# A change to a kernel

A Trainium2 kernel in Tile. Each change is traced through the code before it is run; then its result is given, and at the end why.

## The kernel

This version passes the check below.

~~~python
from collections import deque
from contextlib import ExitStack
import concourse.bass as bass
import concourse.tile as tile
from concourse import mybir
from concourse._compat import with_exitstack
from concourse.masks import make_identity
F32 = mybir.dt.float32
I32 = mybir.dt.int32
U32 = mybir.dt.uint32
AF = mybir.ActivationFunctionType
ALU = mybir.AluOpType
AX = mybir.AxisListType
PSUM = bass.MemoryType.PSUM
DRAM = bass.MemoryType.DRAM
P = 128
S = 512
D = 1024
NH = 16
DH = 64
NE = 16
F = 512
NS = S // P
NC = D // P
NFC = F // P
LN_EPS = 1e-5
HEAD_EPS = 1e-6
NEG = -1e30
LOWEST = -3e38
LAST = 3
SLOTS = 5
@with_exitstack
def flamingo_layer(
    ctx: ExitStack,
    tc: tile.TileContext,
    x: bass.AP,
    ctx_in: bass.AP,
    g_xattn: bass.AP,
    g_ffn: bass.AP,
    wi: bass.AP,
    bi: bass.AP,
    wf: bass.AP,
    bf: bass.AP,
    ln_scale: bass.AP,
    router_w: bass.AP,
    gate_w: bass.AP,
    up_w: bass.AP,
    down_w: bass.AP,
    sh_gate_w: bass.AP,
    sh_up_w: bass.AP,
    sh_down_w: bass.AP,
    out: bass.AP,
):
    nc = tc.nc
    B = x.shape[0]
    T = B * S
    NT = T // P
    NJ = 2 * T // P + NE - 1
    out_rows = out.rearrange("b s d -> (b s) d")
    def bcast(ap: bass.AP, axis: int, n: int) -> bass.AP:
        ap = ap.unsqueeze(axis)
        shape = list(ap.shape)
        shape[axis] = n
        return ap.to_broadcast(shape)
    const = ctx.enter_context(tc.tile_pool(name="const", bufs=1))
    dram = ctx.enter_context(tc.tile_pool(name="dram", bufs=1, space=DRAM))
    ident = const.tile([P, P], F32, name="ident")
    make_identity(nc, ident)
    mhalf = const.tile([P, NH], F32, name="mhalf")
    nc.gpsimd.memset(mhalf, -0.5)
    gates_t = const.tile([P, 2], F32, name="gates_t")
    nc.sync.dma_start(gates_t[:, 0:1], g_xattn.unsqueeze(0).to_broadcast([P, 1]))
    nc.sync.dma_start(gates_t[:, 1:2], g_ffn.unsqueeze(0).to_broadcast([P, 1]))
    tg = const.tile([P, 2], F32, name="tg")
    nc.scalar.activation(tg, gates_t, AF.Tanh)
    tgx, tgf = tg[:, 0:1], tg[:, 1:2]
    logits = const.tile([P, NT, NE], F32, name="logits")
    mean2 = const.tile([P, NT], F32, name="mean2")
    rstd2 = const.tile([P, NT], F32, name="rstd2")
    x1_d = [dram.tile([P, D], F32, name=f"x1_d{i}") for i in range(NT)]
    base_d = [dram.tile([P, D], F32, name=f"base_d{i}") for i in range(NT)]
    yT_d = [dram.tile([P, NC * P], F32, name=f"yT_d{i}") for i in range(NT)]
    y_d = dram.tile([T, D], F32, name="y_d")
    nm_d = [dram.tile([NH, P], F32, name=f"nm_d{i}") for i in range(NT)]
    e_d = [dram.tile([NH, P], F32, name=f"e_d{i}") for i in range(NT)]
    routed_d = dram.tile([NJ * P, D], F32, name="routed_d")
    def inverse_deviation(pool, mv, eps: float, shape, out_ap=None):
        ve = pool.tile(shape, F32, tag="ve", name="ve")
        nc.gpsimd.tensor_scalar(ve, mv, eps, None, ALU.add)
        if out_ap is None:
            out_ap = pool.tile(shape, F32, tag="rstd", name="rstd")
        nc.gpsimd.tensor_tensor(out_ap, ve, mhalf[:, : shape[1]], ALU.pow)
        return out_ap
    def row_stats(pool, row):
        st = pool.tile([P, 2, 6], F32, tag="bst", name="bst")
        for k in range(2):
            nc.vector.bn_stats(st[:, k, :], row[:, k * 512 : (k + 1) * 512])
        mv = pool.tile([P, 2], F32, tag="bmv", name="bmv")
        nc.vector.bn_aggr(mv, st.rearrange("p a b -> p (a b)"))
        return mv
    ps = ctx.enter_context(tc.tile_pool(name="ps", bufs=2, space=PSUM))
    rs = ctx.enter_context(tc.tile_pool(name="rs", bufs=1))
    class Unit:
        def __init__(self, run, load=None):
            self.run, self.load = run, load
        def ready(self):
            if self.load is not None:
                self.load()
                self.load = None
    units: deque[Unit] = deque()
    def fill(n: int = 1):
        for _ in range(n):
            if not units:
                return
            unit = units.popleft()
            unit.ready()
            for k in range(min(2, len(units))):
                units[k].ready()
            unit.run()
    def shared_pair(pool, j: int, gate_up, down, store):
        st: dict = {}
        def load_y():
            st["yT"] = pool.tile([P, NC, 2 * P], F32, tag="yT2", name="yT2", bufs=2)
            for t in range(2):
                nc.sync.dma_start(
                    st["yT"][:, :, t * P : (t + 1) * P],
                    yT_d[2 * j + t].rearrange("p (c t) -> p c t", t=P),
                )
        def load_chunk(k: int):
            if k == 0:
                load_y()
            st[k] = gate_up(k)
        def chunk(k: int):
            if k == 0:
                st["hT"] = pool.tile([P, 2 * NFC, 2 * P], F32, tag="hT2", name="hT2", bufs=1)
            wg, wu = st.pop(k)
            pg = ps.tile([P, 2, 2 * P], F32, tag="g", name="pgu")
            for n, w in enumerate((wg, wu)):
                for c in range(NC):
                    nc.tensor.matmul(
                        pg[:, n, :], lhsT=w[:, c, :], rhs=st["yT"][:, c, :],
                        start=(c == 0), stop=(c == NC - 1),
                    )
            act = pool.tile([P, 2 * P], F32, tag="act", name="act", bufs=2)
            nc.scalar.activation(act, pg[:, 0, :], AF.Silu)
            nc.vector.tensor_mul(st["hT"][:, k, :], act, pg[:, 1, :])
        def load_row(t: int):
            st["row", t] = pool.tile([P, D], F32, tag="base", name="base", bufs=2)
            nc.sync.dma_start(st["row", t], x1_d[2 * j + t])
        def project_down(t: int, half: int):
            cols = slice(half * 512, (half + 1) * 512)
            po = ps.tile([P, 512], F32, tag="o", name="pso")
            for k in range(2 * NFC):
                nc.tensor.matmul(
                    po, lhsT=st["hT"][:, k, t * P : (t + 1) * P], rhs=down(k)[:, cols],
                    start=(k == 0), stop=(k == 2 * NFC - 1),
                )
            row = st["row", t]
            nc.vector.scalar_tensor_tensor(row[:, cols], po, tgf, row[:, cols], ALU.mult, ALU.add)
            if half == 1:
                store(2 * j + t, row)
        us = [Unit(lambda k=k: chunk(k), lambda k=k: load_chunk(k)) for k in range(2 * NFC)]
        for t in range(2):
            us.append(Unit(lambda t=t: project_down(t, 0), lambda t=t: load_row(t)))
            us.append(Unit(lambda t=t: project_down(t, 1)))
        return us
    early = ExitStack()
    sh = early.enter_context(tc.tile_pool(name="sh", bufs=1, side="right"))
    sh_down = sh.tile([P, 2 * NFC, D], F32, name="sh_down")
    def stream(k: int):
        cols = slice(k * P, (k + 1) * P)
        wg = sh.tile([P, NC, P], F32, tag="swg", name="swg", bufs=2)
        nc.sync.dma_start(wg, sh_gate_w[:, cols].rearrange("(c p) f -> p c f", p=P))
        wu = sh.tile([P, NC, P], F32, tag="swu", name="swu", bufs=2)
        nc.sync.dma_start(wu, sh_up_w[:, cols].rearrange("(c p) f -> p c f", p=P))
        return wg, wu
    def keep_base(i: int, row):
        nc.sync.dma_start(base_d[i], row)
    with ExitStack() as actx:
        ac = actx.enter_context(tc.tile_pool(name="ac", bufs=1))
        wk = actx.enter_context(tc.tile_pool(name="wk", bufs=2))
        sm = actx.enter_context(tc.tile_pool(name="sm", bufs=3))
        gt = actx.enter_context(tc.tile_pool(name="gt", bufs=2))
        class Tok:
            pass
        toks: dict[int, Tok] = {}
        def load_x(i: int):
            q = toks[i] = Tok()
            b, c = i // NS, i % NS
            q.x = wk.tile([P, D], F32, tag="x", name="x_sb", bufs=3)
            nc.sync.dma_start(q.x, x[b, c * P : (c + 1) * P, :])
        def load_kv(i: int):
            q, b, c = toks[i], i // NS, i % NS
            q.kv = wk.tile([P, D], F32, tag="kv", name="kv")
            nc.sync.dma_start(q.kv, ctx_in[b, c * P : (c + 1) * P, :])
        load_x(0)
        load_kv(0)
        setup = ExitStack()
        su = setup.enter_context(tc.tile_pool(name="su", bufs=1, side="right"))
        w3 = su.tile([P, 3 * NC, 32], F32, name="w3")
        nc.sync.dma_start(w3[:, :, 0:NH], wi.rearrange("(c p) h -> p c h", p=P))
        nc.sync.dma_start(w3[:, :, NH:], wf.rearrange("(c p) h -> p c h", p=P))
        wgt = ac.tile([P, 2 * NC, 32], F32, name="wgt")
        nc.vector.tensor_copy(wgt[:, 0:NC, :], w3[:, 0:NC, :])
        nc.vector.tensor_add(wgt[:, NC:, :], w3[:, NC : 2 * NC, :], w3[:, 2 * NC :, :])
        bias_i = ac.tile([NH, 1], F32, name="bias_i")
        bias_f = ac.tile([NH, 1], F32, name="bias_f")
        nc.sync.dma_start(bias_i, bi.unsqueeze(1))
        nc.sync.dma_start(bias_f, bf.unsqueeze(1))
        ones = ac.tile([NH, P], F32, name="ones")
        nc.gpsimd.memset(ones, 1.0)
        lnsc = ac.tile([P, D], F32, name="lnsc")
        nc.sync.dma_start(lnsc, ln_scale.unsqueeze(0).to_broadcast([P, D]))
        nc.vector.tensor_scalar(lnsc, lnsc, tgx, None, ALU.mult)
        rw = su.tile([NE, D], F32, name="rw")
        nc.sync.dma_start(rw, router_w)
        rwT = ac.tile([P, NC, 32], F32, name="rwT")
        nc.vector.memset(rwT, 0.0)
        prw = ps.tile([P, NC, NE], F32, tag="tr", name="prw")
        for c in range(NC):
            nc.tensor.transpose(prw[:, c, :], rw[:, c * P : (c + 1) * P], ident[:NE, :NE])
        nc.scalar.copy(rwT[:, :, 0:NE], prw)
        sums = ac.tile([P, 48], F32, name="sums")
        nc.vector.memset(sums, 0.0)
        groups = ident.rearrange("p (g j) -> p j g", j=32)
        nc.vector.reduce_sum(sums[:, 0:NH], groups[:, 0:NH, :], AX.X)
        nc.vector.reduce_sum(sums[:, 32:48], groups[:, NH:, :], AX.X)
        setup.close()
        vs = [ac.tile([P, NH, DH + 1], F32, name=f"v{k}") for k in range(2)]
        for v in vs:
            nc.gpsimd.memset(v[:, :, DH : DH + 1], 1.0)
        state = ac.tile([P, NH // 2, DH + 1], F32, name="state")
        def transposed(dst, src_of, copies):
            for half in range(2):
                pt = ps.tile([P, 4, P], F32, tag="tr", name="pt")
                for k in range(4):
                    nc.tensor.transpose(pt[:, k, :], src_of(half * 4 + k), ident)
                copies[half](dst[:, half * 4 : half * 4 + 4, :], pt)
        def in_groups(w, moving, n):
            pp = ps.tile([P, P], F32, tag="tr", name="pp")
            for c in range(n):
                nc.tensor.matmul(
                    pp[c % 4 * 32 : (c % 4 + 1) * 32, :], lhsT=w[:, c, :], rhs=moving(c),
                    start=(c < 4), stop=(c >= n - 4),
                )
            parts = gt.tile([P, P], F32, tag="parts", name="parts")
            nc.scalar.copy(parts, pp)
            return parts
        def normed(row, mean, rstd):
            o = wk.tile([P, D], F32, tag="row", name="row", bufs=2)
            nc.vector.tensor_scalar(o, row, mean, rstd, ALU.subtract, ALU.mult)
            return o
        def prep_norm(i: int):
            q = toks[i]
            mv = row_stats(sm, q.x)
            rstd = inverse_deviation(sm, mv[:, 1:2], LN_EPS, [P, 1])
            q.xn = normed(q.x, mv[:, 0:1], rstd)
        def prep_values(i: int):
            q = toks[i]
            q.v = vs[i % 2]
            heads = q.kv.rearrange("p (h d) -> p h d", d=DH)
            mean = sm.tile([P, NH], F32, tag="vmean", name="vmean")
            nc.vector.reduce_sum(mean, heads, AX.X)
            nc.vector.scalar_tensor_tensor(
                q.v[:, :, 0:DH], bcast(mean, 2, DH), -1.0 / DH, heads, ALU.mult, ALU.add
            )
        def prep_queries(i: int):
            q = toks[i]
            q.qT = wk.tile([P, NC, P], F32, tag="qT", name="qT")
            transposed(q.qT, lambda c: q.xn[:, c * P : (c + 1) * P], [nc.scalar.copy] * 2)
        def prep_keys(i: int):
            q = toks[i]
            q.kT = wk.tile([P, NC, P], F32, tag="kT", name="kT")
            transposed(q.kT, lambda c: q.kv[:, c * P : (c + 1) * P], [nc.vector.tensor_copy] * 2)
        def prep_gates(i: int):
            q, last, first = toks[i], i % NS == NS - 1, i % NS == 0
            parts = in_groups(wgt, lambda c: (q.qT if c < NC else q.kT)[:, c % NC, :], 2 * NC)
            pg = ps.tile([48, P], F32, tag="tr", name="pg")
            nc.tensor.matmul(pg, lhsT=sums, rhs=parts, start=True, stop=True)
            def row(name, bufs=2):
                return gt.tile([NH, P], F32, tag=name, name=name, bufs=bufs)
            f, a = row("f"), row("a")
            nc.scalar.copy(f, pg[32:48, :])
            nc.vector.tensor_scalar(a, pg[0:NH, :], bias_i, None, ALU.add)
            nc.vector.tensor_scalar(f, f, bias_f, None, ALU.add)
            z, u, lnu, eq = (row(n, 1) for n in ("z", "u", "lnu", "eq"))
            nc.vector.scalar_tensor_tensor(z, f, -1.0, f, ALU.mult, ALU.min)
            nc.scalar.activation(z, z, AF.Exp)
            nc.vector.tensor_scalar(u, z, 1.0, None, ALU.add)
            nc.scalar.activation(lnu, u, AF.Ln)
            nc.vector.tensor_scalar(u, u, -1.0, None, ALU.add)
            nc.vector.tensor_scalar(eq, u, 0.0, None, ALU.is_equal)
            nc.vector.tensor_add(u, u, eq)
            nc.vector.reciprocal(u, u)
            nc.vector.tensor_mul(u, u, z)
            nc.vector.tensor_mul(lnu, lnu, u)
            nc.vector.tensor_mul(eq, eq, z)
            nc.vector.tensor_add(lnu, lnu, eq)
            nc.vector.scalar_tensor_tensor(f, f, 0.0, lnu, ALU.min, ALU.subtract)
            q.cum, q.m = row("cum"), row("m")
            before = None if first else toks[i - 1]
            nc.vector.tensor_tensor_scan(
                q.cum, ones, f, 0.0 if first else before.cum[:, P - 1 : P], ALU.mult, ALU.add
            )
            nc.vector.tensor_sub(a, a, q.cum)
            nc.vector.tensor_tensor_scan(
                q.m, a, a, LOWEST if first else before.m[:, P - 1 : P], ALU.max, ALU.max
            )
            nm = row("nm")
            nc.vector.tensor_scalar(nm, q.m, -1.0, None, ALU.mult)
            nc.sync.dma_start(nm_d[i], nm)
            q.d = wk.tile([P, NH, P], F32, tag="d", name="d")
            nc.sync.dma_start(q.d, nm_d[i].unsqueeze(0).to_broadcast([P, NH, P]))
            if not first:
                e = row("e")
                nc.scalar.activation(e, q.m, AF.Exp, bias=before.m[:, P - 1 : P], scale=-1.0)
                nc.sync.dma_start(e_d[i], e)
                q.eb = wk.tile([P, NC, P], F32, tag="eb", name="eb")
                for hh in range(2):
                    nc.sync.dma_start(
                        q.eb[hh * DH : (hh + 1) * DH, :, :],
                        e_d[i].rearrange("(c a) s -> a c s", a=2)[hh]
                        .unsqueeze(0).to_broadcast([DH, NC, P]),
                    )
            en = row("en")
            nc.vector.tensor_add(en, q.cum, q.m)
            nc.scalar.activation(en, en, AF.Exp, scale=-1.0)
            q.gates = [a, en]
            if not last:
                w = row("w")
                nc.scalar.activation(w, a, AF.Exp, bias=nm[:, P - 1 : P])
                q.gates.append(w)
        def prep_columns(i: int):
            q, last, first = toks[i], i % NS == NS - 1, i % NS == 0
            n = len(q.gates)
            pc = ps.tile([P, 3, NH], F32, tag="tr", name="pc")
            for k, g in enumerate(q.gates):
                nc.tensor.transpose(pc[:, k, :], g, ident[:NH, :NH])
            q.cols = sm.tile([P, 3, NH], F32, tag="cols", name="cols", bufs=2)
            nc.vector.tensor_copy(q.cols[:, 0:n, :], pc[:, 0:n, :])
            if not first:
                q.decay = sm.tile([P, NC], F32, tag="decay", name="decay", bufs=2)
                nc.gpsimd.tensor_copy(q.decay, q.eb[:, :, P - 1])
                nc.vector.scalar_tensor_tensor(
                    q.eb, q.eb, DH**-0.5, q.qT, ALU.mult, ALU.mult
                )
            if not last:
                q.wv = wk.tile([P, NH, DH + 1], F32, tag="wv", name="wv", bufs=1)
                nc.gpsimd.tensor_tensor(
                    q.wv, q.v, bcast(q.cols[:, 2, :], 2, DH + 1), ALU.mult
                )
            nc.gpsimd.affine_select(
                out=q.d, in_=q.d, compare_op=ALU.is_ge, fill=NEG, base=0,
                pattern=[[0, NH], [1, P]], channel_multiplier=-1,
            )
        def prep_weights(i: int, g: int):
            q = toks[i]
            for h in range(8 * g, 8 * g + 8):
                nc.scalar.activation(q.d[:, h, :], q.d[:, h, :], AF.Exp, bias=q.cols[:, 0, h : h + 1])
        def scores(i: int, g: int):
            q = toks[i]
            banks = [ps.tile([P, 4, P], F32, tag="a", name="psc") for _ in range(2)]
            for k in range(8):
                h = 8 * g + k
                lanes = slice((h % 2) * DH, (h % 2 + 1) * DH)
                nc.tensor.matmul(
                    banks[h % 2][:, k // 2, :], lhsT=q.kT[lanes, h // 2, :],
                    rhs=q.qT[lanes, h // 2, :], start=True, stop=True,
                )
            d = q.d.rearrange("p (h a) s -> p a h s", a=2)
            for hh in range(2):
                half = d[:, hh, 4 * g : 4 * g + 4, :]
                nc.vector.scalar_tensor_tensor(half, banks[hh], DH**-0.5, half, ALU.mult, ALU.mult)
        def values(i: int, g: int):
            q, first = toks[i], i % NS == 0
            if g == 0:
                q.u = wk.tile([P, NH, DH + 1], F32, tag="u", name="u_sb", bufs=1)
                q.sq = wk.tile([P, NH, DH], F32, tag="sq", name="sq", bufs=1)
            banks = [ps.tile([P, 4, DH + 1], F32, tag="o", name="pav") for _ in range(2)]
            if not first:
                for k in range(4):
                    for hh in range(2):
                        lanes = slice(hh * DH, (hh + 1) * DH)
                        nc.tensor.matmul(
                            banks[hh][:, k, :], lhsT=q.eb[lanes, 4 * g + k, :],
                            rhs=state[lanes, 4 * g + k, :], start=(k == 0), stop=False,
                        )
            for hh in range(2):
                for k in range(4):
                    h = 8 * g + 2 * k + hh
                    nc.tensor.matmul(
                        banks[hh][:, k, :], lhsT=q.d[:, h, :], rhs=q.v[:, h, :], start=first, stop=first or k == 3
                    )
                out = q.u.rearrange("p (k a) e -> p a k e", a=2)[:, hh, 4 * g : 4 * g + 4, :]
                nc.scalar.copy(out, banks[hh])
                out = q.sq.rearrange("p (k a) e -> p a k e", a=2)[:, hh, 4 * g : 4 * g + 4, :]
                nc.scalar.activation(out, banks[hh][:, :, 0:DH], AF.Square)
        def grow(i: int):
            q, first = toks[i], i % NS == 0
            if not first:
                nc.gpsimd.tensor_tensor(state, state, bcast(q.decay, 2, DH + 1), ALU.mult)
            for g in range(2):
                pst = ps.tile([P, 4, DH + 1], F32, tag="o", name="pst")
                for k in range(4):
                    for hh in range(2):
                        h = 8 * g + 2 * k + hh
                        nc.tensor.matmul(
                            pst[hh * DH : (hh + 1) * DH, k, :], lhsT=q.kv[:, h * DH : (h + 1) * DH],
                            rhs=q.wv[:, h, :], start=True, stop=True,
                        )
                s = state[:, 4 * g : 4 * g + 4, :]
                if first:
                    nc.vector.tensor_copy(s, pst)
                else:
                    nc.vector.tensor_tensor(s, s, pst, ALU.add)
        def head_scale(i: int):
            q = toks[i]
            nrm = sm.tile([P, NH], F32, tag="nrm", name="nrm")
            sums = q.u[:, :, DH : DH + 1].rearrange("p h o -> p (h o)")
            nc.vector.scalar_tensor_tensor(nrm, sums, -1.0, sums, ALU.mult, ALU.max)
            nc.vector.tensor_max(nrm, nrm, q.cols[:, 1, :])
            nc.vector.tensor_scalar(nrm, nrm, HEAD_EPS, None, ALU.add)
            nc.vector.scalar_tensor_tensor(nrm, nrm, HEAD_EPS, nrm, ALU.mult, ALU.mult)
            var = sm.tile([P, NH], F32, tag="var", name="var")
            nc.vector.reduce_sum(var, q.sq, AX.X)
            nc.vector.scalar_tensor_tensor(var, var, 1.0 / DH, nrm, ALU.mult, ALU.add)
            q.scale = sm.tile([P, NH], F32, tag="hrstd", name="hrstd")
            nc.gpsimd.tensor_tensor(q.scale, var, mhalf, ALU.pow)
        def head_norm(i: int):
            q = toks[i]
            hv = q.u[:, :, 0:DH]
            nc.vector.tensor_tensor(hv, hv, bcast(q.scale, 2, DH), ALU.mult)
            nc.vector.tensor_tensor(hv, hv, lnsc.rearrange("p (h d) -> p h d", d=DH), ALU.mult)
            xs = q.x.rearrange("p (h d) -> p h d", d=DH)
            nc.vector.tensor_tensor(xs, xs, hv, ALU.add)
        def finish_rows(i: int):
            q = toks[i]
            nc.sync.dma_start(x1_d[i], q.x)
            mv = row_stats(sm, q.x)
            rstd = inverse_deviation(sm, mv[:, 1:2], LN_EPS, [P, 1])
            q.y = normed(q.x, mv[:, 0:1], rstd)
            nc.sync.dma_start(y_d[i * P : (i + 1) * P, :], q.y)
        def finish_route(i: int):
            q = toks[i]
            yT = wk.tile([P, NC, P], F32, tag="yT", name="yT", bufs=1)
            transposed(
                yT, lambda c: q.y[:, c * P : (c + 1) * P], [nc.scalar.copy, nc.vector.tensor_copy]
            )
            nc.sync.dma_start(yT_d[i], yT.rearrange("p c t -> p (c t)"))
            parts = in_groups(rwT, lambda c: yT[:, c, :], NC)
            pl = ps.tile([P, NE], F32, tag="tr", name="pl")
            nc.tensor.matmul(pl, lhsT=parts, rhs=sums[:, 0:NE], start=True, stop=True)
            nc.vector.tensor_copy(logits[:, i, :], pl)
            if i % 2 == 1 and i // 2 < NT // 2 - LAST:
                units.extend(shared_pair(sh, i // 2, stream, lambda k: sh_down[:, k, :], keep_base))
        load_x(1)
        load_kv(1)
        prep_norm(0)
        prep_queries(0)
        prep_keys(0)
        prep_gates(0)
        prep_values(0)
        prep_columns(0)
        prep_norm(1)
        prep_weights(0, 0)
        prep_weights(0, 1)
        nc.sync.dma_start(sh_down, sh_down_w.rearrange("(c p) d -> p c d", p=P))
        for i in range(NT):
            nxt, last = i + 1 < NT, i % NS == NS - 1
            if nxt:
                prep_queries(i + 1)
                prep_keys(i + 1)
            scores(i, 0)
            if i > 0:
                head_norm(i - 1)
            fill()
            if nxt:
                prep_gates(i + 1)
            scores(i, 1)
            if i > 0:
                finish_rows(i - 1)
            if i + 2 < NT:
                load_x(i + 2)
            fill()
            values(i, 0)
            if nxt:
                prep_values(i + 1)
            fill()
            values(i, 1)
            head_scale(i)
            if not last:
                grow(i)
            if i + 2 < NT:
                load_kv(i + 2)
            if nxt:
                prep_columns(i + 1)
                prep_weights(i + 1, 0)
            fill()
            if i > 0:
                finish_route(i - 1)
            if nxt:
                prep_weights(i + 1, 1)
            if i + 2 < NT:
                prep_norm(i + 2)
            fill(SLOTS - 4)
        head_norm(NT - 1)
        finish_rows(NT - 1)
        fill()
        finish_route(NT - 1)
    wts = ctx.enter_context(tc.tile_pool(name="wts", bufs=2))
    loaded = []
    def weights(gate: bass.AP, up: bass.AP):
        wg = wts.tile([P, NC, F], F32, tag="wg", name="wg")
        wu = wts.tile([P, NC, F], F32, tag="wu", name="wu")
        nc.sync.dma_start(wg, gate)
        loaded.append(nc.sync.dma_start(wu, up).ins)
        return wg, wu
    slot_i = rs.tile([P, 2, NT], I32, name="slot_i")
    wtop = rs.tile([P, 2, NT], F32, name="wtop")
    tok_i = rs.tile([P, NJ], I32, name="tok_i")
    exp_i = rs.tile([1, NJ], I32, name="exp_i")
    def routing():
        with tc.tile_pool(name="rt", bufs=1, side="right") as rt:
            _routing(rt)
    def _routing(rt):
        def big(name, tag=None):
            return rt.tile([P, NT, NE], F32, tag=tag or name, name=name)
        def iota(name, n, base, step, mult):
            t = rt.tile([P, n], I32, tag="iota_i", name=name + "_i")
            nc.gpsimd.iota(t, pattern=[[step, n]], base=base, channel_multiplier=mult)
            o = rt.tile([P, n], F32, name=name)
            nc.gpsimd.tensor_copy(o, t)
            return o
        col_e = iota("col_e", NE, 0, 1, 0)
        col_p = iota("col_p", P, 0, 1, 0)
        col_j = iota("col_j", NJ, 0, 1, 0)
        col_full = iota("col_full", NT, 0, P, 0)
        tokid = iota("tokid", NT, 0, P, 1)
        ones_p = rt.tile([P, P], F32, name="ones_p")
        nc.gpsimd.memset(ones_p, 1.0)
        before = rt.tile([P, P], F32, name="before")
        nc.gpsimd.affine_select(
            out=before, in_=ones_p, compare_op=ALU.is_gt, fill=0.0, base=0,
            pattern=[[1, P]], channel_multiplier=-1,
        )
        ones_l = rt.tile([P, max(NT, NE)], F32, name="ones_l")
        nc.gpsimd.memset(ones_l, 1.0)
        prob = big("prob")
        red = rt.tile([P, NT], F32, name="red")
        nc.vector.reduce_max(red, logits, AX.X)
        nc.vector.tensor_tensor(prob, logits, bcast(red, 2, NE), ALU.subtract)
        nc.scalar.activation(prob, prob, AF.Exp)
        nc.vector.reduce_sum(red, prob, AX.X)
        nc.vector.reciprocal(red, red)
        nc.vector.tensor_tensor(prob, prob, bcast(red, 2, NE), ALU.mult)
        top = rt.tile([P, NT, 8], F32, name="top")
        top_at = rt.tile([P, NT, 8], U32, name="top_at")
        for i in range(NT):
            nc.vector.max(top[:, i, :], prob[:, i, :])
            nc.vector.max_index(top_at[:, i, :], top[:, i, :], prob[:, i, :])
        at = rt.tile([P, 2, NT], F32, name="at")
        nc.vector.tensor_copy(at, top_at[:, :, 0:2].rearrange("p i k -> p k i"))
        nc.vector.reduce_sum(red, top[:, :, 0:2], AX.X)
        nc.vector.reciprocal(red, red)
        nc.vector.tensor_scalar(red, red, tgf, None, ALU.mult)
        nc.vector.tensor_tensor(
            wtop, top[:, :, 0:2].rearrange("p i k -> p k i"), bcast(red, 1, 2), ALU.mult
        )
        hot = []
        for k in range(2):
            o = big(f"hot{k}")
            nc.vector.tensor_tensor(o, bcast(col_e, 1, NT), bcast(at[:, k, :], 2, NE), ALU.is_equal)
            hot.append(o)
        both = big("both", tag="prob")
        nc.vector.tensor_add(both, hot[0], hot[1])
        pin = ps.tile([P, NT, NE], F32, tag="tr", name="pin")
        nc.tensor.matmul(pin.rearrange("p i e -> p (i e)"), lhsT=before, rhs=both.rearrange("p i e -> p (i e)"), start=True, stop=True)
        ptot = ps.tile([P, NT, NE], F32, tag="tr", name="ptot")
        nc.tensor.matmul(ptot.rearrange("p i e -> p (i e)"), lhsT=ones_p, rhs=both.rearrange("p i e -> p (i e)"), start=True, stop=True)
        tots = rt.tile([P, NE, NT], F32, name="tots")
        nc.vector.tensor_copy(tots, ptot.rearrange("p i e -> p e i"))
        upto = rt.tile([P, NE, NT], F32, name="upto")
        for e in range(NE):
            nc.vector.tensor_tensor_scan(upto[:, e, :], ones_l[:, :NT], tots[:, e, :], 0.0, ALU.mult, ALU.add)
        full = rt.tile([P, NE, NT], F32, tag="full", name="full")
        count = upto[:, :, NT - 1 : NT].rearrange("p e o -> p (e o)")
        nc.vector.tensor_tensor(full, bcast(count, 2, NT), bcast(col_full, 1, NE), ALU.is_gt)
        ntile = rt.tile([P, NE], F32, name="ntile")
        nc.vector.reduce_sum(ntile, full, AX.X)
        end = rt.tile([P, NE], F32, name="end")
        nc.vector.tensor_tensor_scan(end, ones_l[:, :NE], ntile, 0.0, ALU.mult, ALU.add)
        start = rt.tile([P, NE], F32, name="start")
        nc.vector.tensor_sub(start, end, ntile)
        nc.vector.tensor_scalar(start, start, float(P), None, ALU.mult)
        nc.vector.tensor_sub(upto, upto, tots)
        nc.vector.tensor_tensor(upto, upto, bcast(start, 2, NT), ALU.add)
        pos = big("pos")
        nc.vector.tensor_tensor(pos, pin, upto.rearrange("p e i -> p i e"), ALU.add)
        slot = rt.tile([P, 2, NT], F32, name="slot")
        for k in range(2):
            nc.vector.tensor_mul(hot[k], hot[k], pos)
            nc.vector.reduce_sum(slot[:, k, :], hot[k], AX.X)
        nc.vector.tensor_copy(slot_i, slot)
        past = rt.tile([1, NJ, NE], F32, name="past")
        nc.vector.tensor_tensor(past, bcast(end[0:1, :], 1, NJ), bcast(col_j[0:1, :], 2, NE), ALU.is_le)
        expert = rt.tile([1, NJ], F32, name="expert")
        nc.vector.reduce_sum(expert, past, AX.X)
        nc.vector.tensor_scalar(expert, expert, float(NE - 1), None, ALU.min)
        nc.vector.tensor_copy(exp_i, expert)
        hi_i = rt.tile([P, 2, NT], I32, name="hi_i")
        lo_i = rt.tile([P, 2, NT], I32, name="lo_i")
        nc.vector.tensor_scalar(hi_i, slot_i, 7, None, ALU.arith_shift_right)
        nc.vector.tensor_scalar(lo_i, slot_i, P - 1, None, ALU.bitwise_and)
        hi = rt.tile([P, 2, NT], F32, name="hi")
        lo = rt.tile([P, 2, NT], F32, name="lo")
        nc.vector.tensor_copy(hi, hi_i)
        nc.vector.tensor_copy(lo, lo_i)
        ptok = ps.tile([P, NJ], F32, tag="tr", name="ptok")
        for n in range(2 * NT):
            k, i = n // NT, n % NT
            place = rt.tile([P, P], F32, tag="place", name="place", bufs=3)
            nc.vector.tensor_scalar(place, col_p, lo[:, k, i : i + 1], None, ALU.is_equal)
            which = rt.tile([P, NJ], F32, tag="which", name="which", bufs=3)
            nc.vector.tensor_scalar(
                which, col_j, hi[:, k, i : i + 1], tokid[:, i : i + 1], ALU.is_equal, ALU.mult
            )
            nc.tensor.matmul(ptok, lhsT=place, rhs=which, start=(n == 0), stop=(n == 2 * NT - 1))
        nc.vector.tensor_copy(tok_i, ptok)
    routing()
    fill(len(units))
    early.close()
    mv_ = ctx.enter_context(tc.tile_pool(name="moe", bufs=2))
    wtd = ctx.enter_context(tc.tile_pool(name="wtd", bufs=2))
    def weights_down(down: bass.AP):
        wd = wtd.tile([P, NFC, D], F32, tag="wd", name="wd")
        loaded.append(nc.sync.dma_start(wd, down).ins)
        return wd
    def rows_transposed(row):
        xT = mv_.tile([P, NC, P], F32, tag="xT", name="xT")
        for half in range(2):
            pt = ps.tile([P, 4, P], F32, tag="tr", name="ptx")
            for k in range(4):
                c = half * 4 + k
                nc.tensor.transpose(pt[:, k, :], row[:, c * P : (c + 1) * P], ident)
            nc.scalar.copy(xT[:, half * 4 : half * 4 + 4, :], pt)
        return xT
    def hidden(xT, wg, wu):
        pg = ps.tile([P, F], F32, tag="g", name="pgate")
        pu = ps.tile([P, F], F32, tag="a", name="pup")
        for c in range(NC):
            nc.tensor.matmul(pg, lhsT=xT[:, c, :], rhs=wg[:, c, :], start=(c == 0), stop=(c == NC - 1))
            nc.tensor.matmul(pu, lhsT=xT[:, c, :], rhs=wu[:, c, :], start=(c == 0), stop=(c == NC - 1))
        hid = mv_.tile([P, F], F32, tag="hid", name="hid", bufs=2)
        nc.scalar.activation(hid, pg, AF.Silu)
        nc.vector.tensor_mul(hid, hid, pu)
        return hid
    def project(hid, wd, out):
        pt = ps.tile([P, NFC, P], F32, tag="tr", name="pth")
        for c in range(NFC):
            nc.tensor.transpose(pt[:, c, :], hid[:, c * P : (c + 1) * P], ident)
        hT = mv_.tile([P, NFC, P], F32, tag="hT", name="hT")
        nc.vector.tensor_copy(hT, pt)
        for half in range(2):
            cols = slice(half * 512, (half + 1) * 512)
            po = ps.tile([P, 512], F32, tag="o", name="po")
            for c in range(NFC):
                nc.tensor.matmul(
                    po, lhsT=hT[:, c, :], rhs=wd[:, c, cols], start=(c == 0), stop=(c == NFC - 1)
                )
            out(half, cols, po)
    def expert_of(j: int):
        with tc.issue_after(loaded[-1]):
            return nc.sync.value_load(exp_i[0:1, j : j + 1], min_val=0, max_val=NE - 1)
    def expert_weights(j: int):
        if loaded:
            e = bass.ds(expert_of(j), 1)
        else:
            e = bass.ds(nc.sync.value_load(exp_i[0:1, j : j + 1], min_val=0, max_val=NE - 1), 1)
        return weights(
            gate_w[e].rearrange("o (c p) f -> p (o c) f", p=P),
            up_w[e].rearrange("o (c p) f -> p (o c) f", p=P),
        )
    def expert_down(j: int):
        return weights_down(down_w[bass.ds(expert_of(j), 1)].rearrange("o (c p) d -> p (o c) d", p=P))
    def gathered(src, index):
        t = mv_.tile([P, D], F32, tag="gat", name="gat", bufs=4)
        nc.gpsimd.indirect_dma_start(
            out=t, out_offset=None, in_=src[:], in_offset=bass.IndirectOffsetOnAxis(ap=index, axis=0)
        )
        return t
    gat = {j: gathered(y_d, tok_i[:, j : j + 1]) for j in range(2)}
    wgu = {j: expert_weights(j) for j in range(2)}
    wdn = {0: expert_down(0)}
    xTs = {0: rows_transposed(gat.pop(0))}
    hids = {}
    for j in range(NJ + 1):
        if j + 2 < NJ:
            gat[j + 2] = gathered(y_d, tok_i[:, j + 2 : j + 3])
        if j + 1 < NJ:
            xTs[j + 1] = rows_transposed(gat.pop(j + 1))
        if j < NJ:
            hids[j] = hidden(xTs.pop(j), *wgu.pop(j))
        if j >= 1:
            yo = mv_.tile([P, D], F32, tag="yo", name="yo")
            def evict(half, cols, po, yo=yo):
                (nc.scalar.copy if half == 0 else nc.vector.tensor_copy)(yo[:, cols], po)
            project(hids.pop(j - 1), wdn.pop(j - 1), evict)
            nc.scalar.dma_start(routed_d[(j - 1) * P : j * P, :], yo)
        if j + 2 < NJ:
            wgu[j + 2] = expert_weights(j + 2)
        if 1 <= j + 1 < NJ:
            wdn[j + 1] = expert_down(j + 1)
    def combine(i: int, row=None):
        if row is None:
            row = mv_.tile([P, D], F32, tag="sum", name="sum", bufs=3)
            nc.sync.dma_start(row, base_d[i])
        for k in range(2):
            r = gathered(routed_d, slot_i[:, k, i : i + 1])
            nc.vector.scalar_tensor_tensor(row, r, wtop[:, k, i : i + 1], row, ALU.mult, ALU.add)
        nc.scalar.dma_start(out_rows[i * P : (i + 1) * P, :], row)
    halves = []
    for k in range(2):
        cols = slice(k * F, (k + 1) * F)
        wg, wu = weights(
            sh_gate_w[:, cols].rearrange("(c p) f -> p c f", p=P),
            sh_up_w[:, cols].rearrange("(c p) f -> p c f", p=P),
        )
        halves.append((wg, wu, weights_down(sh_down_w[cols, :].rearrange("(c p) d -> p c d", p=P))))
    def held(k: int):
        wg, wu, _ = halves[k // NFC]
        cols = slice(k % NFC * P, (k % NFC + 1) * P)
        return wg[:, :, cols], wu[:, :, cols]
    for j in range(NT // 2 - LAST, NT // 2):
        units.extend(shared_pair(mv_, j, held, lambda k: halves[k // NFC][2][:, k % NFC, :], combine))
    todo = deque(range(NT - 2 * LAST))
    n = len(units)
    while units:
        fill()
        while todo and len(todo) > len(units) * (NT - 2 * LAST) // n:
            combine(todo.popleft())
_INS = [
    "x", "ctx_2048", "g_xattn", "g_ffn",
    "L0_xattn_Wi", "L0_xattn_bi", "L0_xattn_Wf", "L0_xattn_bf", "L0_xattn_ln_scale",
    "L0_ffn_router_w", "L0_ffn_gate_w", "L0_ffn_up_w", "L0_ffn_down_w",
    "L0_ffn_shared_gate_w", "L0_ffn_shared_up_w", "L0_ffn_shared_down_w",
]
def kernel(**inputs):
    import numpy as _np
    import concourse.bacc as _bacc
    import concourse.tile as _tile
    from concourse import mybir as _mybir
    from concourse.bass_utils import run_bass_kernel_spmd as _run
    nc = _bacc.Bacc("TRN2", target_bir_lowering=False, num_devices=1)
    arrays, args = {}, []
    for name in _INS:
        a = _np.ascontiguousarray(inputs[name])
        arrays[f"in_{name}_dram"] = a
        args.append(
            nc.dram_tensor(f"in_{name}_dram", a.shape, _mybir.dt.from_np(a.dtype), kind="ExternalInput").ap()
        )
    shape = inputs["x"].shape
    args.append(nc.dram_tensor("out_0_dram", shape, _mybir.dt.float32, kind="ExternalOutput").ap())
    with _tile.TileContext(nc) as tc:
        flamingo_layer(tc, *args)
    r = _run(nc, [arrays], core_ids=[0])
    return r.results[0]["out_0_dram"]
~~~

## The check

Each version is built for the chip and then run in the instruction-level simulator with its race detector on. The run must end, and the outputs must be finite and agree with the reference within bounds. A version can fail by a data race, a semaphore race, a deadlock, NaN or inf, wrong values, a read of memory that it has not written, or a refusal by the build. The simulator fills memory that was never written with NaN and refuses most reads of bytes that still belong to an earlier tile. Tile gives a tile its slot at its first write; tiles of one tag take their slots in the order in which the code first writes them, while other ready work may be reordered; a deadlock over slots is found when the kernel is built.

## Change 1, to the kernel above

~~~diff
--- before.py
+++ after.py
@@ -28,6 +28,7 @@
 NEG = -1e30
 LOWEST = -3e38
 LAST = 3
+SINGLE = 6
 SLOTS = 5
 @with_exitstack
 def flamingo_layer(
@@ -101,30 +102,29 @@
     ps = ctx.enter_context(tc.tile_pool(name="ps", bufs=2, space=PSUM))
     rs = ctx.enter_context(tc.tile_pool(name="rs", bufs=1))
     class Unit:
-        def __init__(self, run, load=None):
-            self.run, self.load = run, load
+        def __init__(self, run, load=None, cost=1.0):
+            self.run, self.load, self.cost = run, load, cost
         def ready(self):
             if self.load is not None:
                 self.load()
                 self.load = None
     units: deque[Unit] = deque()
-    def fill(n: int = 1):
-        for _ in range(n):
-            if not units:
-                return
+    def fill(n: float = 1):
+        while n > 0 and units:
             unit = units.popleft()
+            n -= unit.cost
             unit.ready()
             for k in range(min(2, len(units))):
                 units[k].ready()
             unit.run()
-    def shared_pair(pool, j: int, gate_up, down, store):
+    def shared_units(pool, tiles, gate_up, down, store):
         st: dict = {}
+        n = len(tiles) * P
         def load_y():
             st["yT"] = pool.tile([P, NC, 2 * P], F32, tag="yT2", name="yT2", bufs=2)
-            for t in range(2):
+            for t, i in enumerate(tiles):
                 nc.sync.dma_start(
-                    st["yT"][:, :, t * P : (t + 1) * P],
-                    yT_d[2 * j + t].rearrange("p (c t) -> p c t", t=P),
+                    st["yT"][:, :, t * P : (t + 1) * P], yT_d[i].rearrange("p (c t) -> p c t", t=P)
                 )
         def load_chunk(k: int):
             if k == 0:
@@ -135,18 +135,18 @@
                 st["hT"] = pool.tile([P, 2 * NFC, 2 * P], F32, tag="hT2", name="hT2", bufs=1)
             wg, wu = st.pop(k)
             pg = ps.tile([P, 2, 2 * P], F32, tag="g", name="pgu")
-            for n, w in enumerate((wg, wu)):
+            for half, w in enumerate((wg, wu)):
                 for c in range(NC):
                     nc.tensor.matmul(
-                        pg[:, n, :], lhsT=w[:, c, :], rhs=st["yT"][:, c, :],
+                        pg[:, half, :n], lhsT=w[:, c, :], rhs=st["yT"][:, c, :n],
                         start=(c == 0), stop=(c == NC - 1),
                     )
             act = pool.tile([P, 2 * P], F32, tag="act", name="act", bufs=2)
-            nc.scalar.activation(act, pg[:, 0, :], AF.Silu)
-            nc.vector.tensor_mul(st["hT"][:, k, :], act, pg[:, 1, :])
+            nc.scalar.activation(act[:, :n], pg[:, 0, :n], AF.Silu)
+            nc.vector.tensor_mul(st["hT"][:, k, :n], act[:, :n], pg[:, 1, :n])
         def load_row(t: int):
             st["row", t] = pool.tile([P, D], F32, tag="base", name="base", bufs=2)
-            nc.sync.dma_start(st["row", t], x1_d[2 * j + t])
+            nc.sync.dma_start(st["row", t], x1_d[tiles[t]])
         def project_down(t: int, half: int):
             cols = slice(half * 512, (half + 1) * 512)
             po = ps.tile([P, 512], F32, tag="o", name="pso")
@@ -158,9 +158,10 @@
             row = st["row", t]
             nc.vector.scalar_tensor_tensor(row[:, cols], po, tgf, row[:, cols], ALU.mult, ALU.add)
             if half == 1:
-                store(2 * j + t, row)
-        us = [Unit(lambda k=k: chunk(k), lambda k=k: load_chunk(k)) for k in range(2 * NFC)]
-        for t in range(2):
+                store(tiles[t], row)
+        cost = len(tiles) / 2
+        us = [Unit(lambda k=k: chunk(k), lambda k=k: load_chunk(k), cost) for k in range(2 * NFC)]
+        for t in range(len(tiles)):
             us.append(Unit(lambda t=t: project_down(t, 0), lambda t=t: load_row(t)))
             us.append(Unit(lambda t=t: project_down(t, 1)))
         return us
@@ -212,7 +213,7 @@
         lnsc = ac.tile([P, D], F32, name="lnsc")
         nc.sync.dma_start(lnsc, ln_scale.unsqueeze(0).to_broadcast([P, D]))
         nc.vector.tensor_scalar(lnsc, lnsc, tgx, None, ALU.mult)
-        rw = su.tile([NE, D], F32, name="rw")
+        rw = wk.tile([NE, D], F32, tag="u", name="rw", bufs=1)
         nc.sync.dma_start(rw, router_w)
         rwT = ac.tile([P, NC, 32], F32, name="rwT")
         nc.vector.memset(rwT, 0.0)
@@ -229,7 +230,8 @@
         vs = [ac.tile([P, NH, DH + 1], F32, name=f"v{k}") for k in range(2)]
         for v in vs:
             nc.gpsimd.memset(v[:, :, DH : DH + 1], 1.0)
-        state = ac.tile([P, NH // 2, DH + 1], F32, name="state")
+        state = ac.tile([P, NH // 2, 2 * (DH + 1)], F32, name="state")
+        nc.gpsimd.memset(state, 0.0)
         def transposed(dst, src_of, copies):
             for half in range(2):
                 pt = ps.tile([P, 4, P], F32, tag="tr", name="pt")
@@ -340,7 +342,7 @@
             nc.vector.tensor_copy(q.cols[:, 0:n, :], pc[:, 0:n, :])
             if not first:
                 q.decay = sm.tile([P, NC], F32, tag="decay", name="decay", bufs=2)
-                nc.gpsimd.tensor_copy(q.decay, q.eb[:, :, P - 1])
+                nc.vector.tensor_copy(q.decay, q.eb[:, :, P - 1])
                 nc.vector.scalar_tensor_tensor(
                     q.eb, q.eb, DH**-0.5, q.qT, ALU.mult, ALU.mult
                 )
@@ -370,35 +372,39 @@
             d = q.d.rearrange("p (h a) s -> p a h s", a=2)
             for hh in range(2):
                 half = d[:, hh, 4 * g : 4 * g + 4, :]
-                nc.vector.scalar_tensor_tensor(half, banks[hh], DH**-0.5, half, ALU.mult, ALU.mult)
+                q.scored = nc.vector.scalar_tensor_tensor(
+                    half, banks[hh], DH**-0.5, half, ALU.mult, ALU.mult
+                ).ins
         def values(i: int, g: int):
             q, first = toks[i], i % NS == 0
             if g == 0:
                 q.u = wk.tile([P, NH, DH + 1], F32, tag="u", name="u_sb", bufs=1)
                 q.sq = wk.tile([P, NH, DH], F32, tag="sq", name="sq", bufs=1)
-            banks = [ps.tile([P, 4, DH + 1], F32, tag="o", name="pav") for _ in range(2)]
-            if not first:
-                for k in range(4):
-                    for hh in range(2):
-                        lanes = slice(hh * DH, (hh + 1) * DH)
-                        nc.tensor.matmul(
-                            banks[hh][:, k, :], lhsT=q.eb[lanes, 4 * g + k, :],
-                            rhs=state[lanes, 4 * g + k, :], start=(k == 0), stop=False,
-                        )
-            for hh in range(2):
-                for k in range(4):
-                    h = 8 * g + 2 * k + hh
+            pav = ps.tile([P, 4, DH + 1], F32, tag="o", name="pav")
+            for k in range(2):
+                c = 2 * g + k
+                if not first:
                     nc.tensor.matmul(
-                        banks[hh][:, k, :], lhsT=q.d[:, h, :], rhs=q.v[:, h, :], start=first, stop=first or k == 3
+                        pav[:, 2 * k : 2 * k + 2, :].rearrange("p a e -> p (a e)"),
+                        lhsT=q.eb[:, c, :], rhs=state[:, c, :], start=True, stop=False,
                     )
-                out = q.u.rearrange("p (k a) e -> p a k e", a=2)[:, hh, 4 * g : 4 * g + 4, :]
-                nc.scalar.copy(out, banks[hh])
-                out = q.sq.rearrange("p (k a) e -> p a k e", a=2)[:, hh, 4 * g : 4 * g + 4, :]
-                nc.scalar.activation(out, banks[hh][:, :, 0:DH], AF.Square)
+                for hh in range(2):
+                    h = 2 * c + hh
+                    nc.tensor.matmul(
+                        pav[:, 2 * k + hh, :], lhsT=q.d[:, h, :], rhs=q.v[:, h, :],
+                        start=first, stop=first or hh == 1,
+                    )
+            heads = slice(4 * g, 4 * g + 4)
+            nc.scalar.copy(q.u[:, heads, :], pav)
+            nc.scalar.activation(q.sq[:, heads, :], pav[:, :, 0:DH], AF.Square)
         def grow(i: int):
             q, first = toks[i], i % NS == 0
+            parts = [(slice(hh * DH, (hh + 1) * DH), slice(hh * (DH + 1), (hh + 1) * (DH + 1))) for hh in range(2)]
             if not first:
-                nc.gpsimd.tensor_tensor(state, state, bcast(q.decay, 2, DH + 1), ALU.mult)
+                for lanes, cols in parts:
+                    nc.gpsimd.tensor_tensor(
+                        state[lanes, :, cols], state[lanes, :, cols], bcast(q.decay[lanes, :], 2, DH + 1), ALU.mult
+                    )
             for g in range(2):
                 pst = ps.tile([P, 4, DH + 1], F32, tag="o", name="pst")
                 for k in range(4):
@@ -408,11 +414,12 @@
                             pst[hh * DH : (hh + 1) * DH, k, :], lhsT=q.kv[:, h * DH : (h + 1) * DH],
                             rhs=q.wv[:, h, :], start=True, stop=True,
                         )
-                s = state[:, 4 * g : 4 * g + 4, :]
-                if first:
-                    nc.vector.tensor_copy(s, pst)
-                else:
-                    nc.vector.tensor_tensor(s, s, pst, ALU.add)
+                for lanes, cols in parts:
+                    s = state[lanes, 4 * g : 4 * g + 4, cols]
+                    if first:
+                        nc.vector.tensor_copy(s, pst[lanes])
+                    else:
+                        nc.vector.tensor_tensor(s, s, pst[lanes], ALU.add)
         def head_scale(i: int):
             q = toks[i]
             nrm = sm.tile([P, NH], F32, tag="nrm", name="nrm")
@@ -429,10 +436,13 @@
         def head_norm(i: int):
             q = toks[i]
             hv = q.u[:, :, 0:DH]
-            nc.vector.tensor_tensor(hv, hv, bcast(q.scale, 2, DH), ALU.mult)
-            nc.vector.tensor_tensor(hv, hv, lnsc.rearrange("p (h d) -> p h d", d=DH), ALU.mult)
             xs = q.x.rearrange("p (h d) -> p h d", d=DH)
-            nc.vector.tensor_tensor(xs, xs, hv, ALU.add)
+            with ExitStack() as order:
+                if i + 1 < NT:
+                    order.enter_context(tc.issue_after(toks[i + 1].scored))
+                nc.vector.tensor_tensor(hv, hv, bcast(q.scale, 2, DH), ALU.mult)
+                nc.vector.tensor_tensor(hv, hv, lnsc.rearrange("p (h d) -> p h d", d=DH), ALU.mult)
+                nc.vector.tensor_tensor(xs, xs, hv, ALU.add)
         def finish_rows(i: int):
             q = toks[i]
             nc.sync.dma_start(x1_d[i], q.x)
@@ -451,8 +461,10 @@
             pl = ps.tile([P, NE], F32, tag="tr", name="pl")
             nc.tensor.matmul(pl, lhsT=parts, rhs=sums[:, 0:NE], start=True, stop=True)
             nc.vector.tensor_copy(logits[:, i, :], pl)
-            if i % 2 == 1 and i // 2 < NT // 2 - LAST:
-                units.extend(shared_pair(sh, i // 2, stream, lambda k: sh_down[:, k, :], keep_base))
+            alone = i < SINGLE
+            if (alone or i % 2 == 1) and i < NT - 2 * LAST:
+                tiles = [i] if alone else [i - 1, i]
+                units.extend(shared_units(sh, tiles, stream, lambda k: sh_down[:, k, :], keep_base))
         load_x(1)
         load_kv(1)
         prep_norm(0)
@@ -483,10 +495,14 @@
                 load_x(i + 2)
             fill()
             values(i, 0)
+            values(i, 1)
             if nxt:
                 prep_values(i + 1)
+            if i > 0:
+                finish_route(i - 1)
             fill()
-            values(i, 1)
+            values(i, 2)
+            values(i, 3)
             head_scale(i)
             if not last:
                 grow(i)
@@ -496,8 +512,6 @@
                 prep_columns(i + 1)
                 prep_weights(i + 1, 0)
             fill()
-            if i > 0:
-                finish_route(i - 1)
             if nxt:
                 prep_weights(i + 1, 1)
             if i + 2 < NT:
@@ -731,7 +745,7 @@
         cols = slice(k % NFC * P, (k % NFC + 1) * P)
         return wg[:, :, cols], wu[:, :, cols]
     for j in range(NT // 2 - LAST, NT // 2):
-        units.extend(shared_pair(mv_, j, held, lambda k: halves[k // NFC][2][:, k % NFC, :], combine))
+        units.extend(shared_units(mv_, [2 * j, 2 * j + 1], held, lambda k: halves[k // NFC][2][:, k % NFC, :], combine))
     todo = deque(range(NT - 2 * LAST))
     n = len(units)
     while units:
~~~

### Trace

1. Hunks in order.
 - `SINGLE = 6`.
 - `Unit` gains `cost`, and `fill` spends cost.
 - `shared_pair` becomes `shared_units` over a list `tiles`, with `:n` slices on `yT2`, `hT2`, `act` and the PSUM tag `g`.
 - `rw` moves from pool `su` to `wk` tag `u`.
 - `state` widens to [128, 8, 130] and is zeroed on gpsimd.
 - The `q.decay` copy moves to vector.
 - `scores` records `q.scored`.
 - `values` takes four groups of four heads in one `o` bank.
 - `grow` works on two lane halves.
 - `head_norm` runs under `issue_after`.
 - The queueing rule in `finish_route` changes, and its call moves between `values(i, 1)` and `values(i, 2)`.
 - The tail call to `shared_units` passes a two-tile list.

2. `fill`: can it leave units behind before `early.close()`? Costs are 0.5 for single-tile chunks and 1 otherwise, so total cost never exceeds the count. In `fill(len(units))`, after any prefix the remaining `n` is at least the number of units left, so `while n > 0 and units` stops only on an empty queue. The tail loop has cost 1 everywhere, one unit per call as before.

3. Which tiles are covered? B is not printed. With B=4, NT=16 and the in-loop condition is `i < NT - 2 * LAST` = 10. Tiles 0 to 5 go alone, 7 queues [6,7], 9 queues [8,9]. The tail j=5..7 takes 10..15. `todo` is 0..9, each with `base_d` stored by `keep_base`. With NT=8, tiles 0 and 1 go alone and the tail takes 2..7. No tile is lost or doubled for either.

4. Single-tile buffers: is an unwritten half read? `load_y` writes `yT2[:, :, 0:128]` and the matmul reads `st["yT"][:, c, :n]` with n=128. `pg[:, half, :n]`, `act[:, :n]` and `hT[:, k, :n]` all agree. `project_down` has only t=0 and reads hT columns 0:128. The renamed loop variable `half` keeps the closure `n` from being shadowed. The second start in bank `g` clears bits only, after half 0 has finished accumulating, and the Trainium skill's PSUM page says the data stays.

5. Slots in the look-ahead. Popping chunk 0 readies chunks 1 and 2; chunk 2's `swg` waits for chunk 0's slot (bufs=2). Chunk 0 needs only the `yT2`, `swg` and `swu` DMAs already ahead of it on sync, so no cycle forms. With half costs, one fill runs two units in the same pop, ready, run sequence. Next tile's chunk 0 is readied no earlier than when proj 0 is popped, after all eight chunks of the current tile, so `yT2` (bufs=2) and `hT2` (bufs=1, taken in `run`) free in order. `base` takes one row per single tile.

6. `rw` in tag `u`: 16 x 4096 bytes within the 4160-byte slot. It is written by its DMA and read by eight transposes into `prw` during setup. `q.u` is first written in `values(0, 0)`, later in the code, so the release has an end. `q.u` is fully rewritten: heads 0-3, 4-7, 8-11, 12-15. `head_scale` reads it after all four.

7. Space, B=4, bytes per partition.
 - const about 1792, rs 640.
 - ac: 2048+64+512+4096+1024+192+8320+4160 = 20416.
 - wk: 12288+40960+16384+8320+8192 = 86144.
 - sm about 1700, gt 11264.
 - sh: 32768+16384+16384+8192+2048+8192 = 83968.
 - su now 3072.

 The sum is about 208996, against roughly 212992 usable. Before it was 2080 less in ac and 4096 more in su, 211012. The peak falls; PSUM stays at four tags of two banks.

8. `state`. Rows 0-63 hold columns 0:65 for head 2c, rows 64-127 hold 65:130 for head 2c+1. Who writes the other quarters? `nc.gpsimd.memset(state, 0.0)`, and `parts` never touches them. A new sequence's first token copies over the diagonal parts only, so zeros persist. In `grow`, `state[lanes, 4g:4g+4, cols]` and `pst[lanes]` are both [64,4,65] on the same partitions, and the gpsimd multiply has [64,8,65] with `decay[lanes]` broadcast; no PSUM operand reaches gpsimd. The vector add has one PSUM input.

9. `values`. g=3, k=1 gives c=7, heads 14 and 15, in range. `eb[:, c, :]` has head 2c on lanes 0-63 and 2c+1 above, so K=128 against the block-diagonal state gives each head its own product in columns 0:65 and 65:130. Then h=2c and 2c+1 accumulate with start=False onto bits just set. Next, k=1 starts with a clear of the bank: is k=0 lost? Its sums are complete and only bits are cleared, so the data stays. On PE these writes share one bank, and matmuls complete in program order by the TensorE page. For a first token every matmul is start and stop, with no accumulation. The tile is 1040 bytes, one bank. Only hh=1 carries stop, but the skill's PSUM page gives stop no hardware effect.

10. Is `scores` finished when `values` needs it? `scores` still uses g=0,1 with eight heads; both calls precede `values(i, 0)`. The fourfold range is called 0,1,2,3, with `grow` after 3, so state is read before its update. `prep_values(i+1)` writes `vs[(i+1) % 2]`, the other buffer.

11. `issue_after`: is `toks[i + 1].scored` present? `head_norm(i-1)` follows `scores(i, 0)`, which sets it on toks[i]. The final `head_norm(NT-1)` skips the block. All three ops are vector, like `scored`. Does `scored` depend on `head_norm`? It needs kT, qT, `q.d` and an `a` bank, none of them produced by `head_norm(i-1)`; the edge agrees with code order, so it closes no loop. `q.u(i)` then waits for `head_norm(i-1)`, already ahead.

12. Moved `finish_route(i-1)`: `q.y` comes from `finish_rows(i-1)`, after `scores(i, 1)`. Slots of `row` (bufs=2): xn0, xn1, xn2, y0, xn3, y1. y0 takes xn1's slot after `prep_queries(1)`; y1 takes y0's after `finish_route(0)`. `yT` and `parts` are used up locally. The following `fill` may load `yT_d[i-1]` at once; Tile orders that on the DRAM store.

13. `q.decay` on vector reads `eb[:, :, 127]` just before the in-place multiply; Tile's read-before-write tracking orders the pair, and gpsimd waits on the copy.

14. Weighing. No fault was followed to a failure. The riskiest new access is the full-K read of `state`, closed by the one-time memset; next is the accumulation in a shared bank, closed by each pair finishing before the next start. The forecast is a pass, with residual doubt over slot scheduling in the reordered loop.

Verdict before the run: it passes the check (chance of passing: 88 in 100).

### Result

The version passed the check. It also gave the right result on a Trainium2 chip.

## Why change 1 passed

A near version was refused by the build:

~~~text
ValueError: Not enough space for pool "su" with 7 kb per partition, max_allocated=0 in MemoryType.SB. There was 5.125 kb per partition left
  Pool allocated at kernel.py:200
  line 778, in kernel: flamingo_layer(tc, *args)
~~~

From that version to this one:

~~~diff
--- before.py
+++ after.py
@@ -214,5 +214,5 @@
         nc.sync.dma_start(lnsc, ln_scale.unsqueeze(0).to_broadcast([P, D]))
         nc.vector.tensor_scalar(lnsc, lnsc, tgx, None, ALU.mult)
-        rw = su.tile([NE, D], F32, name="rw")
+        rw = wk.tile([NE, D], F32, tag="u", name="rw", bufs=1)
         nc.sync.dma_start(rw, router_w)
         rwT = ac.tile([P, NC, 32], F32, name="rwT")
~~~

The tightest place is SBUF space while `su` is open. `state` grows from 8 x 65 to 8 x 130 floats, 2080 bytes more per partition in `ac`. The near version differs only in keeping `rw` in `su`: `w3` takes 24 x 32 x 4 = 3072 bytes and `rw` 4096, together the message's 7 KB. It reports 5.125 KB (5248 bytes) left, so the build refuses it, 1920 bytes short. Taking off the 2080 gives 7328 bytes, so the old `su` of 7168 fitted with 160 to spare.

`rw = wk.tile([NE, D], F32, tag="u", name="rw", bufs=1)` leaves 3072 in `su`. Tag `u` already holds a 4160-byte slot for `q.u`, so 4096 bytes add nothing. Setup's transposes read `rw` before `q.u` is first written. The rule comes from the message and from the code's tags.

The widened product reads all 128 lanes of `state`; `nc.gpsimd.memset(state, 0.0)` fills the off-diagonal quarters, which would otherwise be unwritten. No run without that line is shown (not run).

The trace in hindsight. The forecast was right; steps 6 and 7 decided it, finding that `rw` fits the `u` slot and that `su` falls to 3072. Step 7's "The sum is about 208996" does not meet the message: against its 212992 it implies 7068 bytes before `su`, where the message gives 5248, a gap of 1820 that the printed lines do not explain. Its direction holds: the peak drops 4096 - 2080 = 2016. It also rested on B=4, which is not printed, as did step 3. With 5248 left, this version keeps 2176 spare. The pass and the chip's right result settle step 14's doubt over slot scheduling and step 9's shared-bank accumulation for this run.

To carry over. When a change enlarges a persistent tile, re-add the SBUF peak in bytes while short-lived setup pools are open. A setup tile moved to another tag adds no space if it fits that tag's slot; with `bufs=1` the tag's next first write waits for its last read, which must not itself depend on that write.
